# Expert phase: the two per-tile plan tables merged into one, and the second half of each w1 low-part cut moved from Vector to GpSimd

A Trainium2 kernel in raw Bass, reviewed for correctness before it was run.

## The reference

~~~python
import numpy as np
import jax
import jax.numpy as jnp
def _softmax(x, axis=-1):
    return jax.nn.softmax(x, axis=axis)
def _gelu(x):
    return jax.nn.gelu(x, approximate=True)
def _silu(x):
    return jax.nn.silu(x)
def _sigmoid(x):
    return jax.nn.sigmoid(x)
def _layernorm(x, axis=-1, eps=1e-05):
    m = jnp.mean(x, axis=axis, keepdims=True)
    v = jnp.var(x, axis=axis, keepdims=True)
    return (x - m) / jnp.sqrt(v + eps)
def _scatter_add(tgt, idx, src, axis=0):
    return tgt.at[idx].add(src)
def _segment_sum(src, seg, n):
    return jax.ops.segment_sum(src, seg, n)
kernel_name = 'mk_flamingo_gated_d1_seqx_r4_9675d2'
def setup_inputs(seed: int=0):
    np.random.seed(seed)
    _w = jnp.asarray
    def _rec_inputs():
        import jax
        import jax.numpy as jnp
        _rk = jax.random.key(seed)
        x = -0.0005146 + 1 * jax.random.normal(jax.random.fold_in(_rk, 1), (4, 1024, 256), jnp.float32)
        _lenS = 1024 - jax.random.randint(jax.random.fold_in(_rk, 7), (4,), 0, max(1, 1024 // 4) + 1, jnp.int32)
        _lenS2 = 64 - jax.random.randint(jax.random.fold_in(_rk, 8), (4,), 0, max(1, 64 // 4) + 1, jnp.int32)
        _ctx_768P = jax.random.normal(jax.random.fold_in(_rk, 11), (4, 16, 192), jnp.float32)
        _ctx_768c = jax.random.dirichlet(jax.random.fold_in(_rk, 511), 0.3 * jnp.ones((16,), jnp.float32), (4, 64))
        _ctx_768t = jnp.einsum('bsk,bkd->bsd', _ctx_768c, _ctx_768P)
        _ctx_768t = _ctx_768t * jax.lax.rsqrt(jnp.mean(jnp.square(_ctx_768t)) + 1e-12) * 0.953939
        ctx_768 = -0.00040386 + 0.999972 * (_ctx_768t + 0.3 * jax.random.normal(jax.random.fold_in(_rk, 611), (4, 64, 192), jnp.float32))
        _validS = jnp.arange(1024)[None, :] < _lenS[:, None]
        _validS2 = jnp.arange(64)[None, :] < _lenS2[:, None]
        _causal = jnp.tril(jnp.ones((1024, 1024), dtype=bool))
        mask_BxS2_bk0 = jnp.logical_not(jnp.broadcast_to(_validS2[:, :], (4, 64)))
        _g = jax.random.normal(jax.random.fold_in(_rk, 9001), (2, 1), jnp.float32)
        _g = jnp.sign(_g) * jnp.maximum(jnp.abs(_g), 1.0) + (_g == 0) * 1.0
        g_xattn = _g[0]
        g_ffn = _g[1]
        return (x, ctx_768, mask_BxS2_bk0, g_xattn, g_ffn)
    x, ctx_768, mask_BxS2_bk0, g_xattn, g_ffn = _rec_inputs()
    def _L0_xattn_setup():
        import jax, jax.numpy as jnp
        import numpy as np
        DIM_IN, DIM_LAT, DIM_HEAD = (192, 256, 64)
        INNER = max(DIM_LAT, DIM_IN)
        HEADS = INNER // DIM_HEAD
        SCALE = DIM_HEAD ** (-0.5)
        RMS_EPS = 1e-08
        LN_EPS = 1e-05
        def layernorm(x, g, b):
            mu = jnp.mean(x, axis=-1, keepdims=True)
            var = jnp.mean((x - mu) ** 2, axis=-1, keepdims=True)
            return (x - mu) * jax.lax.rsqrt(var + LN_EPS) * g + b
        def rmsnorm(x, gamma):
            norm = jnp.sqrt(jnp.sum(x * x, axis=-1, keepdims=True)) * x.shape[-1] ** (-0.5)
            return x / jnp.maximum(norm, RMS_EPS) * gamma
        key = jax.random.key(seed)
        ks = jax.random.split(key, 12)
        b, n, m = (4, 1024, 128)
        x = jax.random.normal(ks[0], (b, n, DIM_IN), jnp.float32)
        latents = jax.random.normal(ks[1], (b, m, DIM_LAT), jnp.float32)
        mask = jax.random.randint(ks[2], (b, n), 0, 2).astype(bool)
        s = lambda k, sh, fan: jax.random.normal(k, sh, jnp.float32) * fan ** (-0.5)
        return {'x': x, 'latents': latents, 'mask': mask, 'ln_x_g': jnp.ones((DIM_IN,), jnp.float32), 'ln_x_b': jnp.zeros((DIM_IN,), jnp.float32), 'ln_l_g': jnp.ones((DIM_LAT,), jnp.float32), 'ln_l_b': jnp.zeros((DIM_LAT,), jnp.float32), 'qn_g': jnp.ones((DIM_HEAD,), jnp.float32), 'kn_g': jnp.ones((DIM_HEAD,), jnp.float32), 'Wq': s(ks[3], (INNER, DIM_LAT), DIM_LAT), 'Wkv': s(ks[4], (2 * INNER, DIM_IN), DIM_IN), 'Wlkv': s(ks[5], (2 * INNER, DIM_LAT), DIM_LAT), 'Wo': s(ks[6], (DIM_LAT, INNER), INNER), 'bo': jnp.zeros((DIM_LAT,), jnp.float32)}
    _L0_xattn_all = _L0_xattn_setup()
    _L0_xattn_in = {k: v for k, v in _L0_xattn_all.items() if k in ('ln_x_g', 'ln_x_b', 'ln_l_g', 'ln_l_b', 'qn_g', 'kn_g', 'Wq', 'Wkv', 'Wlkv', 'Wo', 'bo')}
    del _L0_xattn_all
    def _L0_ffn_setup():
        import jax, jax.numpy as jnp
        import numpy as np
        EMBED_DIM = 256
        HIDDEN_DIM = 1024
        NUM_EXPERTS = 8
        TOP_K = 2
        key = jax.random.key(seed)
        ks = jax.random.split(key, 4)
        std1 = float(np.sqrt(2.0 / EMBED_DIM))
        std2 = float(np.sqrt(2.0 / HIDDEN_DIM))
        x = jax.random.normal(ks[0], (1, 512, EMBED_DIM), dtype=jnp.float32)
        w_router = jax.random.normal(ks[1], (EMBED_DIM, NUM_EXPERTS), dtype=jnp.float32) * 0.02
        w1 = jax.random.normal(ks[2], (NUM_EXPERTS, EMBED_DIM, HIDDEN_DIM), dtype=jnp.float32) * std1
        b1 = jnp.zeros((NUM_EXPERTS, HIDDEN_DIM), dtype=jnp.float32)
        w2 = jax.random.normal(ks[3], (NUM_EXPERTS, HIDDEN_DIM, EMBED_DIM), dtype=jnp.float32) * std2
        b2 = jnp.zeros((NUM_EXPERTS, EMBED_DIM), dtype=jnp.float32)
        return {'x': x, 'w_router': w_router, 'w1': w1, 'b1': b1, 'w2': w2, 'b2': b2}
    _L0_ffn_all = _L0_ffn_setup()
    _L0_ffn_in = {k: v for k, v in _L0_ffn_all.items() if k in ('w_router', 'w1', 'b1', 'w2', 'b2')}
    del _L0_ffn_all
    return {'x': x, 'ctx_768': ctx_768, 'mask_BxS2_bk0': mask_BxS2_bk0, 'g_xattn': g_xattn, 'g_ffn': g_ffn, 'L0_xattn_ln_x_g': _L0_xattn_in['ln_x_g'], 'L0_xattn_ln_x_b': _L0_xattn_in['ln_x_b'], 'L0_xattn_ln_l_g': _L0_xattn_in['ln_l_g'], 'L0_xattn_ln_l_b': _L0_xattn_in['ln_l_b'], 'L0_xattn_qn_g': _L0_xattn_in['qn_g'], 'L0_xattn_kn_g': _L0_xattn_in['kn_g'], 'L0_xattn_Wq': _L0_xattn_in['Wq'], 'L0_xattn_Wkv': _L0_xattn_in['Wkv'], 'L0_xattn_Wlkv': _L0_xattn_in['Wlkv'], 'L0_xattn_Wo': _L0_xattn_in['Wo'], 'L0_xattn_bo': _L0_xattn_in['bo'], 'L0_ffn_w_router': _L0_ffn_in['w_router'], 'L0_ffn_w1': _L0_ffn_in['w1'], 'L0_ffn_b1': _L0_ffn_in['b1'], 'L0_ffn_w2': _L0_ffn_in['w2'], 'L0_ffn_b2': _L0_ffn_in['b2']}
def reference(x, ctx_768, mask_BxS2_bk0, g_xattn, g_ffn, L0_xattn_ln_x_g, L0_xattn_ln_x_b, L0_xattn_ln_l_g, L0_xattn_ln_l_b, L0_xattn_qn_g, L0_xattn_kn_g, L0_xattn_Wq, L0_xattn_Wkv, L0_xattn_Wlkv, L0_xattn_Wo, L0_xattn_bo, L0_ffn_w_router, L0_ffn_w1, L0_ffn_b1, L0_ffn_w2, L0_ffn_b2):
    import jax
    import jax.numpy as jnp
    def _L0_xattn_ref(x, latents, mask, ln_x_g, ln_x_b, ln_l_g, ln_l_b, qn_g, kn_g, Wq, Wkv, Wlkv, Wo, bo):
        import jax, jax.numpy as jnp
        import numpy as np
        DIM_IN, DIM_LAT, DIM_HEAD = (192, 256, 64)
        INNER = max(DIM_LAT, DIM_IN)
        HEADS = INNER // DIM_HEAD
        SCALE = DIM_HEAD ** (-0.5)
        RMS_EPS = 1e-08
        LN_EPS = 1e-05
        def layernorm(x, g, b):
            mu = jnp.mean(x, axis=-1, keepdims=True)
            var = jnp.mean((x - mu) ** 2, axis=-1, keepdims=True)
            return (x - mu) * jax.lax.rsqrt(var + LN_EPS) * g + b
        def rmsnorm(x, gamma):
            norm = jnp.sqrt(jnp.sum(x * x, axis=-1, keepdims=True)) * x.shape[-1] ** (-0.5)
            return x / jnp.maximum(norm, RMS_EPS) * gamma
        b, n, _ = x.shape
        m = latents.shape[1]
        xn = layernorm(x, ln_x_g, ln_x_b)
        ln = layernorm(latents, ln_l_g, ln_l_b)
        q = ln @ Wq.T
        kv = jnp.concatenate([xn @ Wkv.T, ln @ Wlkv.T], axis=1)
        k, v = (kv[..., :INNER], kv[..., INNER:])
        split_heads = lambda t: t.reshape(t.shape[0], t.shape[1], HEADS, DIM_HEAD).transpose(0, 2, 1, 3)
        q, k, v = (split_heads(q), split_heads(k), split_heads(v))
        qn = rmsnorm(q, qn_g) * SCALE
        kn = rmsnorm(k, kn_g)
        attn = jnp.einsum('bhid,bhjd->bhij', qn, kn)
        full_mask = jnp.pad(mask, ((0, 0), (0, m)), constant_values=True)
        attn = jnp.where(full_mask[:, None, None, :], attn, -jnp.finfo(attn.dtype).max)
        attn = jax.nn.softmax(attn, axis=-1)
        out = jnp.einsum('bhij,bhjd->bhid', attn, v)
        out = out.transpose(0, 2, 1, 3).reshape(b, m, INNER)
        return out @ Wo.T + bo
    def _L0_ffn_ref(x, w_router, w1, b1, w2, b2):
        import jax, jax.numpy as jnp
        import numpy as np
        EMBED_DIM = 256
        HIDDEN_DIM = 1024
        NUM_EXPERTS = 8
        TOP_K = 2
        orig_shape = x.shape
        xf = x.reshape(-1, EMBED_DIM)
        logits = xf @ w_router
        probs = jax.nn.softmax(logits, axis=-1)
        topk_w, topk_idx = jax.lax.top_k(probs, TOP_K)
        mask = jax.nn.one_hot(topk_idx, NUM_EXPERTS, dtype=xf.dtype)
        weights = jnp.sum(topk_w[..., None] * mask, axis=1)
        h = jnp.einsum('te,ieh->tih', xf, w1) + b1
        h = jax.nn.gelu(h)
        out = jnp.einsum('tih,ihe->tie', h, w2) + b2
        out = jnp.sum(out * weights[..., None], axis=1)
        return out.reshape(orig_shape)
    x = x + jnp.tanh(g_xattn[0]) * _L0_xattn_ref(ctx_768, _layernorm(x, axis=-1), mask_BxS2_bk0, L0_xattn_ln_x_g, L0_xattn_ln_x_b, L0_xattn_ln_l_g, L0_xattn_ln_l_b, L0_xattn_qn_g, L0_xattn_kn_g, L0_xattn_Wq, L0_xattn_Wkv, L0_xattn_Wlkv, L0_xattn_Wo, L0_xattn_bo)
    x = x + jnp.tanh(g_ffn[0]) * _L0_ffn_ref(_layernorm(x, axis=-1), L0_ffn_w_router, L0_ffn_w1, L0_ffn_b1, L0_ffn_w2, L0_ffn_b2)
    return x
_drawn_inputs = setup_inputs
def setup_inputs(seed=0):
    import zlib
    import numpy as np
    out = dict(_drawn_inputs(seed))
    spreads = {'L0_xattn_ln_x_g': (1.0, 0.6),
     'L0_xattn_ln_x_b': (0.0, 0.764),
     'L0_xattn_ln_l_g': (1.0, 0.2),
     'L0_xattn_ln_l_b': (0.0, 0.1),
     'L0_xattn_qn_g': (1.0, 0.2),
     'L0_xattn_kn_g': (1.0, 0.2),
     'L0_xattn_bo': (0.0, 0.1),
     'L0_ffn_b1': (0.0, 0.347),
     'L0_ffn_b2': (0.0, 0.356)}
    factors = {'ctx_768': 2.919, 'L0_xattn_Wkv': 2.823}
    for name, (base, spread) in spreads.items():
        noise = np.random.default_rng([zlib.crc32(name.encode()), seed]).standard_normal(out[name].shape)
        drawn = base * np.exp(spread * noise) if base else spread * noise
        out[name] = jnp.asarray(drawn.astype(out[name].dtype))
    for name, factor in factors.items():
        out[name] = (out[name] * factor).astype(out[name].dtype)
    return out
~~~

## The kernel before

This version passed the check below.

Parts that the change does not touch are left out, as marked.

~~~python
from contextlib import ExitStack
import concourse.bass as bass
from concourse import mybir
F32 = mybir.dt.float32
F32R = mybir.dt.float32r
BF16 = mybir.dt.bfloat16
I32 = mybir.dt.int32
U8 = mybir.dt.uint8
ALU = mybir.AluOpType
ACT = mybir.ActivationFunctionType
AX = mybir.AxisListType.X
P = 128
def flamingo_gated_layer(nc, x, ctx_768, mask, g_xattn, g_ffn, ln_x_g, ln_x_b, ln_l_g, ln_l_b, qn_g, kn_g,
                         Wq, Wkv, Wlkv, Wo, bo, w_router, w1, b1, w2, b2, out):
    B, S, D = x.shape
    _, SC, DC = ctx_768.shape
    DH = qn_g.shape[0]
    H = Wq.shape[0] // DH
    NE = w_router.shape[1]
    HID = w1.shape[2]
    T = S // P
    NT = T + 1
    EC = D // P
    QK = 2 * H * DH
    HALF = S // 2
    HT = T // 2
    GROUPS_W = 6
    LATENT_GROUPS = 2 * EC
    GROUPS = LATENT_GROUPS + 2
    KT = NT
    NI = H * KT
    BLOCK = 32
    OUT_SLOTS = 3
    NP_RING = 3
    POOL_LO = (17, 19, 25, 27)
    AHEAD = 2
    EPS, RMS_EPS = 1e-5, 1e-8
    SCALE = float(DH) ** -0.5
    SAFE = 60.0
    TM = 256
    MH = TM // P
    NTOK = B * S
    REGION = NTOK + TM
    ROW = D + 2
    HC = HID // P
    NTILES = 2 * NTOK // TM + NE - 1
    routed = nc.dram_tensor("routed", (NE * REGION, ROW), F32).ap()
    total = nc.dram_tensor("total", (NTOK + TM, D), F32).ap()
    persistent = ExitStack()
    with persistent, nc.allow_non_contiguous_dma(reason="columns of parameters, a few bytes each"):
        pad_rows = persistent.enter_context(nc.sbuf_tensor("pad_rows", [P, MH, ROW], F32))
        pad_at = persistent.enter_context(nc.sbuf_tensor("pad_at", [P, NE], I32))
        tile_count = persistent.enter_context(nc.sbuf_tensor("tile_count", [P, 1], I32))
        tile_row = persistent.enter_context(nc.sbuf_tensor("tile_row", [P, NTILES], I32))
        tile_expert = persistent.enter_context(nc.sbuf_tensor("tile_expert", [P, NTILES], I32))
        tile_last = persistent.enter_context(nc.sbuf_tensor("tile_last", [P, NTILES], I32))
        b1_raw = persistent.enter_context(nc.sbuf_tensor("b1_raw", [P, HC], F32))
        b2_raw = persistent.enter_context(nc.sbuf_tensor("b2_raw", [P, D], F32))
        ident = persistent.enter_context(nc.sbuf_tensor("ident", [P, P], F32))
        xr = persistent.enter_context(nc.sbuf_tensor("xr", [P, T, D], F32))
        xn = persistent.enter_context(nc.sbuf_tensor("xn", [P, T, D], F32))
        Q1 = persistent.enter_context(nc.sbuf_tensor("Q1", [P, H, S], F32R))
        K1 = persistent.enter_context(nc.sbuf_tensor("K1", [P, H, S + P], F32R))
        flat = lambda a: a[:].rearrange("p a b -> p (a b)")
        w1_raw = flat(xr).rearrange("p (c h) -> p c h", c=EC)
        w2_raw = flat(xn).rearrange("p (c d) -> p c d", c=HC)
        w1_hi, w1_lo = (flat(Q1)[:, k * EC * HID:(k + 1) * EC * HID].rearrange("p (c h) -> p c h", c=EC) for k in range(2))
        w2_hi, w2_lo = (flat(K1)[:, k * HC * D:(k + 1) * HC * D].rearrange("p (c d) -> p c d", c=HC) for k in range(2))
        w1_parts = [tuple(w[:, :, k * HID // 2:(k + 1) * HID // 2] for w in (w1_raw, w1_hi, w1_lo)) for k in range(2)]
        w2_parts = [tuple(w[:, k * HC // 2:(k + 1) * HC // 2, :] for w in (w2_raw, w2_hi, w2_lo)) for k in range(2)]
        with ExitStack() as ctx:
            def sb(name, shape, dt=F32):
                return ctx.enter_context(nc.sbuf_tensor(name, shape, dt))
            def sem(name):
                return ctx.enter_context(nc.semaphore(name))
# ... lines 76 to 175 left out
            psS = [ctx.enter_context(nc.psum_tensor(f"psS{i}", [P, S], F32)) for i in range(2)]
            psO = [ctx.enter_context(nc.psum_tensor(f"psO{i}", [P, S], F32)) for i in range(2)]
# ... lines 178 to 248 left out
            NCONST = 16
            NPOOL = 17
            ROUTE = 21
            block = ctx.enter_context(nc.Block())
            def load_sequence(sp, b):
                sp.dma_start(xr[:], x[bass.ds(b, 1)].rearrange("a (t p) d -> p (a t) d", p=P)).then_inc(seq_loaded, 16)
                sp.dma_start(cr[:], ctx_768[bass.ds(b, 1)].rearrange("a s d -> (a s) d")).then_inc(seq_loaded, 16)
                sp.dma_start(mask_u8[:], mask[bass.ds(b, 1)].rearrange("a s -> s a")).then_inc(seq_loaded, 16)
            def store_tokens(sp, b):
                sp.wait_ge(x2_ready, b * T + T)
                sp.dma_start(total[bass.ds(b * S, S)].rearrange("(t p) d -> p t d", p=P), xb[:]).then_inc(x2_stored, 16)
            def value_slots(V, t, p):
                return V[0:p, t, :].rearrange("p (i s d) -> p i s d", i=H // 2, s=3)[:, :, 0:3:2, :]
            def halves(odd):
                return (slice(DH, P), slice(0, DH)) if odd else (slice(0, DH), slice(DH, P))
            def turned_heads(t, keep):
                ps, n = psS[t % 2], P if t < T else SC
                pairs = lambda c: ps[keep, c:c + H // 2 * n].rearrange("p (h n) -> p h n", h=H // 2)
                return pairs(0), pairs(H // 2 * P), slice(t * P, t * P + n)
            def wait_probabilities(eng, b, i):
                before = sum(k < i for k in POOL_LO)
                if i in POOL_LO:
                    eng.wait_ge(p_ready_pool, b * len(POOL_LO) + (before + 1))
                else:
                    eng.wait_ge(p_ready, b * (NI - len(POOL_LO)) + (i - before + 1))
            def probabilities_lo(eng, b, i):
                p = P if i % KT < T else SC
                eng.wait_ge(exp_done, b * NI + (i + 1))
                return eng.tensor_tensor(p_lo[i % NP_RING][0:p, :], p_f32[i % 2][0:p, :],
                                         p_hi[i % NP_RING][0:p, :].bitcast(F32), ALU.subtract)
            def normed_row(eng, b, t):
                if t == 0:
                    eng.wait_ge(rstd2_ready, b + 1)
                    eng.sem_inc(passed, 1)
                eng.tensor_scalar(rows[0][:, t, 0:D], xb[:, t, :], mv2[:, t, 0:1], rstd2[:, t:t + 1], ALU.subtract,
                                  ALU.mult).then_inc(y_ready, 1)
            def norm_group(g):
                if g >= LATENT_GROUPS:
# ... lines 287 to 311 left out
            def _(sp):
# ... lines 313 to 331 left out
                ):
                    sp.dma_start(dst, src).then_inc(consts_loaded, 16)
                sp.dma_start(b1_raw[:], b1[0].rearrange("(c p) -> p c", p=P)).then_inc(raw_loaded, 16)
                sp.dma_start(b2_raw[:], b2[0:1].to_broadcast([P, D])).then_inc(raw_loaded, 16)
                sp.wait_ge(zero_ready, 1)
                sp.dma_start(total[NTOK:NTOK + TM].rearrange("(t p) d -> p t d", p=P),
                             pad_rows[:, :, 0:D]).then_inc(dump_zeroed, 16)
                with sp.Fori(0, B - 1) as b:
                    sp.wait_ge(xn_ready, b * 3 + 3)
# ... lines 341 to 346 left out
                sp.wait_ge(xn_ready, B * 3)
                sp.dma_start(w1_raw, w1[0].rearrange("(c p) h -> p c h", p=P)).then_inc(raw_loaded, 16)
                store_tokens(sp, B - 1)
                sp.wait_ge(logits_done, B)
                sp.dma_start(w2_raw, w2[0].rearrange("(c p) d -> p c d", p=P)).then_inc(raw_loaded, 16)
                sp.wait_ge(pads_known, 1)
                for e in range(NE):
                    at = sp.value_load(pad_at[0:1, e:e + 1], min_val=0, max_val=NE * REGION - TM)
                    sp.dma_start(routed[bass.ds(at, TM)].rearrange("(m p) r -> p m r", p=P), pad_rows[:]).then_inc(pads_filled, 16)
                sp.wait_ge(pads_filled, 16 * NE)
                sp.wait_ge(x2_stored, 16 * B)
                sp.wait_ge(dump_zeroed, 16)
                sp.wait_ge(raw_loaded, 64)
            @block.gpsimd
            def _(pool):
# ... lines 362 to 369 left out
                for a, value in ((wst_c[:, :, DC:2 * P], 0.0), (cn[:, DC:2 * P], 0.0), (lc_hi[:, :, SC:P], 0.0), (lc_lo[:, :, SC:P], 0.0),
                                 (K1[:, :, S + SC:S + P], 0.0), (K2[:, :, S + SC:S + P], 0.0), (V_hi[:], 1.0), (V_lo[:], 0.0)):
                    pool.memset(a if a.dtype == F32 else a.bitcast(F32), value).then_inc(pool_const, 1)
                pool.iota(iota_i[:, 0:8], [[1, 8]], base=0, channel_multiplier=0).then_inc(iota_done, 1)
                pool.iota(iota_i[:, 8:16], [[P, 8]], base=0, channel_multiplier=1).then_inc(iota_done, 1)
# ... lines 375 to 544 left out
            def _(dve):
# ... lines 546 to 551 left out
                def norm_variance(b):
# ... lines 553 to 558 left out
                    dve.tensor_scalar(var_in[:, 0:T], mv[:, 0:T, 1], 1.0 + EPS, EPS * EPS, ALU.mult, ALU.add)
                    dve.tensor_scalar(var_in[0:SC, T:NT], mv[0:SC, T, 1:2], EPS, None, ALU.add).then_inc(var_ready, 1)
                def norm_rows(b, part):
                    if part == 0:
                        dve.wait_ge(rstd_ready, b + 1)
                        dve.tensor_scalar(cn[:, 0:DC], cr[:], mv[0:SC, T, 0:1], rstd[0:SC, T:NT], ALU.subtract,
                                          ALU.mult).then_inc(xn_ready, 1)
                    for t in range(part * HT, part * HT + HT):
                        ins = dve.tensor_scalar(xn[:, t, :], xr[:, t, :], mv[:, t, 0:1], rstd[:, t:t + 1], ALU.subtract, ALU.mult)
                    ins.then_inc(xn_ready, 1)
                NORM_STEPS = (17, 18, 19, 25, 27)
# ... lines 570 to 576 left out
                def mask_to_bias(b, first=False):
                    if not first:
                        dve.wait_ge(exp_done, b * NI)
                        dve.sem_inc(passed, 1)
                    dve.tensor_scalar(mask_bias[:], mask_u8[:], 3e38, -3e38, ALU.mult, ALU.add).then_inc(mask_cut, 1)
                    dve.wait_ge(mask_cut, b + 1)
                    dve.tensor_tensor(mask_bias[:], mask_bias[:], shift[0:SC, :], ALU.min).then_inc(mask_ready, 1)
                def norm_lo(b, g):
                    dve.wait_ge(ln_hi_ready, b * GROUPS + (g + 1))
                    src, hi, lo = norm_group(g)
                    dve.tensor_tensor(lo, src, hi.bitcast(F32), ALU.subtract).then_inc(ln_ready, 1)
                def front(b, with_last):
                    def mean_squares(t):
# ... lines 590 to 593 left out
                        dve.tensor_reduce(ss[0:p, t % 2, 0:n], sq[0:p, t % 2, 0:n * DH].rearrange("p (h d) -> p h d", d=DH),
                                          AX, ALU.add).then_inc(ss_ready, 1)
                        dve.wait_ge(ss_ready, b * NT + (t + 1))
                        dve.tensor_scalar(ssm[0:p, t % 2, 0:n], ss[0:p, t % 2, 0:n], 1.0 / DH, RMS_EPS * RMS_EPS, ALU.mult,
                                          ALU.max).then_inc(ssm_ready, 1)
                        v0 = QK if t < T else H * DH
                        dve.tensor_tensor(value_slots(V_lo, t, p),
                                          psO[t % 2][0:p, v0:v0 + H * DH].rearrange("p (i s d) -> p i s d", i=H // 2, s=2),
                                          value_slots(V_hi, t, p).bitcast(F32), ALU.subtract).then_inc(v_ready, 1)
                    def scale_heads(t):
                        p, n = (P, 8) if t < T else (SC, H)
# ... lines 605 to 638 left out
                def attention(b, between):
# ... lines 640 to 649 left out
                    def quotients(h, n):
# ... lines 651 to 656 left out
                        dve.tensor_tensor(attf[v0:v0 + DH, h // 2, cols], psO[h % 2][v0:v0 + DH, cols], den[v0:v0 + DH, cols],
                                          ALU.mult).then_inc(o_read, 1)
                    def attention_lo(c, n):
                        cols = slice(n * HALF, (n + 1) * HALF)
                        dve.wait_ge(att_hi_ready, b * 2 * EC + (2 * c + n + 1))
                        dve.tensor_tensor(att_lo[:, c, cols], attf[:, c, cols], att_hi[:, c, cols].bitcast(F32),
                                          ALU.subtract).then_inc(att_ready, 1)
                    for i in range(NI):
                        if i not in POOL_LO:
# ... lines 666 to 680 left out
                def residual(b, t):
# ... lines 682 to 684 left out
                    dve.scalar_tensor_tensor(out=xb[:, t, :], in0=out_psum(t), scalar=gate[:, 0:1], in1=xb[:, t, :],
                                             op0=ALU.mult, op1=ALU.add).then_inc(x2_ready, 1)
                def second_stats(b, t):
                    dve.wait_ge(x2_ready, b * T + (t + 1))
                    dve.bn_stats(st2[:, t, :], xb[:, t, :]).then_inc(st2_ready, 1)
                def second_variance(b):
# ... lines 691 to 695 left out
                    dve.wait_ge(mv2_ready, b + 1)
                    dve.tensor_scalar(var2[:], mv2[:, :, 1], EPS, None, ALU.add).then_inc(var2_ready, 1)
                wide = lambda a: a.unsqueeze(2).to_broadcast([P, T, NE])
                experts = expert_id[:].unsqueeze(1).to_broadcast([P, T, NE])
# ... lines 700 to 729 left out
                def router_rows(b):
                    then_step = stepper(b, 17)
                    dve.tensor_tensor(chosen[:].rearrange("p (t e) -> p t e", t=T), hot[:, 0], hot[:, 1],
                                      ALU.add).then_inc(chosen_ready, 1)
                    for k in range(2):
                        dve.tensor_scalar(rows[k][:, :, D:D + 1].rearrange("p t a -> p (t a)"), token_id[:], 0.0, None, ALU.add)
# ... lines 736 to 739 left out
                def router_slots(b):
                    then_step = stepper(b, 18)
                    dve.wait_ge(rank_done, b + 1)
                    for t in range(T):
                        dve.tensor_tensor(base[:, t + 1, :], base[:, t, :], psO[1][:, HALF + t * NE:HALF + (t + 1) * NE],
                                          ALU.add).then_inc(base_ready, 1)
                        dve.wait_ge(base_ready, b * (T + 2) + (t + 1))
                    then_step(dve.tensor_tensor(slot[:], psO[1][:, 0:T * NE].rearrange("p (t e) -> p t e", t=T), base[:, 0:T, :], ALU.add))
                    then_step(dve.tensor_tensor(slot[:], slot[:], region0[:].unsqueeze(1).to_broadcast([P, T, NE]), ALU.add))
                    then_step(dve.tensor_tensor(slot_hot[:], hot[:], slot[:].unsqueeze(1).to_broadcast([P, 2, T, NE]), ALU.mult))
                    dve.tensor_reduce(slot_f[:], slot_hot[:], AX, ALU.add).then_inc(base_ready, 1)
                    dve.wait_ge(base_ready, b * (T + 2) + T + 1)
                    dve.tensor_copy(base[:, 0, :], base[:, T, :]).then_inc(base_ready, 1)
# ... lines 753 to 769 left out
                dve.tensor_copy(tile_id[:], tile_i[:])
                dve.tensor_scalar(region0[:], iota_i[:, 0:8], float(REGION), None, ALU.mult).then_inc(dve_const, 1)
                for g, (src, hi, lo) in enumerate(weight_groups()):
                    dve.wait_ge(w_hi_ready, g + 1)
                    dve.tensor_tensor(lo, src, hi.bitcast(F32), ALU.subtract).then_inc(w_ready, 1)
                norm_part(0, 3)
                norm_part(0, 4)
                dve.wait_ge(consts_loaded, 16 * NCONST)
                dve.tensor_tensor(qg_row[:], qg_row[:], kg_row[:], ALU.mult).then_inc(dve_const, 1)
                dve.scalar_tensor_tensor(out=gqk[:], in0=qg[:], scalar=SCALE, in1=kg[:], op0=ALU.mult,
                                         op1=ALU.mult).then_inc(dve_const, 1)
                dve.wait_ge(dve_const, 2)
                dve.tensor_reduce(shift[:], qg_row[:], AX, ALU.max, apply_absolute_value=True).then_inc(dve_const, 1)
                dve.wait_ge(gate_ready, 1)
                dve.tensor_scalar(tbo[:], bo_row[:], gate[:, 0:1], None, ALU.mult).then_inc(dve_const, 1)
                dve.wait_ge(dve_const, 4)
                dve.tensor_scalar(shift[:], shift[:], -SCALE * DH, SAFE, ALU.mult, ALU.add).then_inc(dve_const, 1)
                dve.wait_ge(dve_const, 6)
                dve.tensor_scalar(shift[:], shift[:], 0.0, None, ALU.min).then_inc(dve_const, 1)
# ... lines 789 to 791 left out
                dve.tensor_scalar(pad_rows[:, :, D:D + 1].rearrange("p m a -> p (m a)"), iota_i[:, 8:8 + MH],
                                  float(NTOK), None, ALU.add).then_inc(dve_const, 1)
                mask_to_bias(0, first=True)
                for g in range(LATENT_GROUPS):
# ... lines 796 to 832 left out
                plan_step = [0]
                def then_plan(ins):
                    plan_step[0] += 1
                    ins.then_inc(plan_ready, 1)
# ... lines 837 to 839 left out
                count = base[:, 0, :]
                dve.tensor_tensor(pad_at[:], count, region0[:], ALU.add).then_inc(pads_known, 1)
                then_plan(dve.tensor_scalar(tiles_i[:], count, float(TM - 1), None, ALU.add))
                then_plan(dve.tensor_scalar(tiles_i[:], tiles_i[:], TM.bit_length() - 1, None, ALU.arith_shift_right))
# ... lines 844 to 846 left out
                for e in range(1, NE):
                    then_plan(dve.tensor_tensor(ends[:, e:e + 1], ends[:, e - 1:e], tiles[:, e:e + 1], ALU.add))
                then_plan(dve.tensor_tensor(begun[:], wide_e(tile_id[:]), wide_t(ends[:]), ALU.is_ge))
                then_plan(dve.tensor_tensor(jumped[:], begun[:], wide_t(jump[:]), ALU.mult))
                then_plan(dve.tensor_reduce(row_f[:], jumped[:], AX, ALU.add))
                then_plan(dve.scalar_tensor_tensor(out=row_f[:], in0=tile_id[:], scalar=float(TM), in1=row_f[:], op0=ALU.mult,
                                                   op1=ALU.add))
                dve.tensor_copy(tile_row[:], row_f[:])
                dve.tensor_reduce(expert_f[:], begun[:, :, 0:NE - 1], AX, ALU.add)
                then_plan(dve.tensor_scalar(tile_id[:], tile_id[:], 1.0, None, ALU.add))
                then_plan(dve.tensor_tensor(begun[:], wide_e(tile_id[:]), wide_t(ends[:]), ALU.is_equal))
                then_plan(dve.tensor_reduce(last_f[:], begun[:, :, 0:NE - 1], AX, ALU.add))
                dve.tensor_copy(tile_expert[:], expert_f[:])
                dve.tensor_copy(tile_count[:], ends[:, NE - 1:NE])
                then_plan(dve.tensor_copy(tile_last[:], last_f[:]))
                for k, (raw, hi, lo) in enumerate(w1_parts + w2_parts):
                    dve.wait_ge(first_hi_ready, k + 1)
                    dve.tensor_tensor(lo, raw, hi.bitcast(F32), ALU.subtract).then_inc(first_cut, 1)
            @block.tensor
            def _(pe):
                pe.wait_ge(ident_ready, 2)
                pe.wait_ge(pool_const, NPOOL)
                pe.wait_ge(weights_loaded, 64)
                rows_qk = [wst_q[:, 0], wst_q[:, 1], wst_l[:, 0], wst_l[:, 1]]
                rows_v = [wst_l[:, 2], wst_l[:, 3]]
                turned = [(psS[0], c * HALF + j * P, rows_qk[j][:, c * P:(c + 1) * P], c) for c in range(EC) for j in range(4)]
                turned += [(psS[1], c * D + j * P, rows_v[j][:, c * P:(c + 1) * P], 2) for c in range(EC) for j in range(2)]
# ... lines 874 to 895 left out
                def front(b, with_router):
                    def turn_context():
# ... lines 898 to 901 left out
                        for c in range(2):
                            pe.transpose(psS[0][:, c * HALF:c * HALF + SC], cn[:, c * P:(c + 1) * P], ident[0:SC, 0:SC]).then_inc(xT_done, 1)
                    def project(t):
                        if t in (0, HT, T):
# ... lines 906 to 1016 left out
                attention(0, False)
                with pe.Fori(1, B) as b:
                    turn_latents(b)
                    project_out(b - 1)
                    front(b, True)
                    attention(b, True)
                project_out(B - 1)
                for hb in range(2):
                    pe.wait_ge(x2_ready, B * T)
                    turn_rows(B - 1, hb)
                logits(B - 1)
                ranks(B - 1)
        experts_phase(nc, (tile_count, tile_row, tile_expert, tile_last), pad_rows, ident,
                      (b1_raw, b2_raw, w1_raw, w2_raw), ((w1_hi, w1_lo), (w2_hi, w2_lo)), (w1_parts, w2_parts),
                      w1, b1, w2, b2, routed, total, out)
def experts_phase(nc, plan, pad_rows, ident, raw, cut_weights, parts, w1, b1, w2, b2, routed, total, out):
    NE, D, HID = w1.shape
    EC, HC = D // P, HID // P
    MH, ROW = pad_rows.shape[1:]
    TM = MH * P
    REGION = routed.shape[0] // NE
    NTOK = REGION - TM
    NQ = HC // 2
    tile_count, tile_row, tile_expert, tile_last = plan
    b1_raw, b2_raw, w1_raw, w2_raw = raw
    w1_parts, w2_parts = parts
    (w1_hi, w1_lo), (w2_hi, w2_lo) = cut_weights
    NTILES = tile_row.shape[1]
    with ExitStack() as ctx:
        def sb(name, shape, dt=F32):
            return ctx.enter_context(nc.sbuf_tensor(name, shape, dt))
        def sem(name):
            return ctx.enter_context(nc.semaphore(name))
        b1_col = sb("b1_col", [P, HC])
        b2_row = sb("b2_row", [P, D])
        xrow = sb("xrow", [P, MH, ROW])
# ... lines 1053 to 1062 left out
        psH = [ctx.enter_context(nc.psum_tensor(f"psH{i}", [P, 2 * TM], F32)) for i in range(NQ)]
        psX = ctx.enter_context(nc.psum_tensor("psX", [P, EC, TM], F32))
        psY = [ctx.enter_context(nc.psum_tensor(f"psY{i}", [P, 512], F32)) for i in range(MH)]
        x_loaded = sem("x_loaded")
        xT_done = sem("xT_done2")
        meta_taken = sem("meta_taken")
        meta_moved = sem("meta_moved")
        xT_hi_ready = sem("xT_hi_ready")
        xT_ready = sem("xT_ready")
        raw_loaded = sem("raw_loaded2")
        w_hi_ready = sem("w_hi_ready2")
        w1_ready = sem("w1_ready")
        w2_ready = sem("w2_ready")
        w_cut = sem("w_cut")
        b1_taken = sem("b1_taken")
        h_done = sem("h_done")
        gelu_done = sem("gelu_done")
        g_hi_ready = sem("g_hi_ready")
        g_ready = sem("g_ready")
        y_done = sem("y_done")
        y_read = sem("y_read")
        y_ready = sem("y_ready2")
        added = sem("added")
        rows_free = sem("rows_free")
        out_stored = sem("out_stored")
        passed = sem("passed2")
        PARTS = len(w1_parts) + len(w2_parts)
        def is_last(eng, t):
            return eng.value_load(tile_last[0:1, bass.ds(t, 1)], min_val=0, max_val=1) > 0
        def count_of(eng):
            return eng.value_load(tile_count[0:1, 0:1], min_val=1, max_val=NTILES)
        def expert_of(eng, t):
            return eng.value_load(tile_expert[0:1, bass.ds(t, 1)], min_val=0, max_val=NE - 1)
        block = ctx.enter_context(nc.Block())
        @block.sync
        def _(sp):
            def load(t):
                row = sp.value_load(tile_row[0:1, bass.ds(t, 1)], min_val=0, max_val=NE * REGION - TM)
                sp.wait_ge(xT_done, t + 1)
                sp.wait_ge(meta_taken, t + 1)
                sp.dma_start(xrow[:], routed[bass.ds(row, TM)].rearrange("(m p) r -> p m r", p=P)).then_inc(x_loaded, 16)
            load(0)
            tiles = count_of(sp)
            with sp.Fori(1, NTILES) as t, sp.If(t < tiles):
                load(t)
            sp.wait_ge(x_loaded, tiles * 16)
            sp.sem_inc(passed, 1)
            sp.wait_ge(added, tiles * 32)
            sp.dma_start(out.rearrange("b s d -> (b s) d"), total[0:NTOK]).then_inc(out_stored, 16)
            sp.wait_ge(out_stored, 16)
        @block.gpsimd
        def _(pool):
            pool.sem_inc(rows_free, 1)
            def load_expert(e):
                pool.dma_start(w1_raw, w1[bass.ds(e, 1)].rearrange("a (c p) h -> p (a c) h", p=P)).then_inc(raw_loaded, 16)
                pool.dma_start(w2_raw, w2[bass.ds(e, 1)].rearrange("a (c p) d -> p (a c) d", p=P)).then_inc(raw_loaded, 16)
                pool.dma_start(b1_raw[:], b1[bass.ds(e, 1)].rearrange("a (c p) -> p (a c)", p=P)).then_inc(raw_loaded, 16)
                pool.dma_start(b2_raw[:], b2[bass.ds(e, 1)].to_broadcast([P, D])).then_inc(raw_loaded, 16)
            pool.wait_ge(w_cut, 1)
            pool.wait_ge(b1_taken, 1)
            pool.wait_ge(x_loaded, 16)
            load_expert(1)
            tiles = count_of(pool)
            with pool.Fori(0, NTILES) as t, pool.If(t < tiles):
                pool.wait_ge(y_ready, t + 1)
                pool.sem_inc(passed, 1)
                for m in range(MH):
                    pool.indirect_dma_start(total, bass.IndirectOffsetOnAxis(ap=token_i[:, m:m + 1], axis=0), y_out[:, m, :],
                                            None, bounds_check=NTOK + TM - 1, compute_op=ALU.add).then_inc(added, 16)
                pool.wait_ge(added, t * 32 + 32)
                pool.sem_inc(rows_free, 1)
                with pool.If(is_last(pool, t)):
                    e = expert_of(pool, t)
                    with pool.If(e < NE - 2):
                        pool.wait_ge(w_cut, e + 2)
                        pool.wait_ge(b1_taken, e + 2)
                        pool.sem_inc(passed, 1)
                        load_expert(nc.s_assert_within(e + 2, 0, NE - 1, skip_runtime_bounds_check_because="the If around it holds it"))
        @block.scalar
        def _(act):
            act.sem_inc(gelu_done, HC)
            def turned_hi(t):
                act.wait_ge(xT_done, t + 2)
                act.activation(xT_hi[:], psX[:], ACT.Copy).then_inc(xT_hi_ready, 1)
            act.activation(b1_col[:], b1_raw[:], ACT.Copy).then_inc(b1_taken, 1)
            turned_hi(0)
            act.wait_ge(b1_taken, 1)
            tiles = count_of(act)
            with act.Fori(0, NTILES) as t, act.If(t < tiles):
                last, e = is_last(act, t), expert_of(act, t)
                for c in range(HC):
                    q = c // 2
                    if c % 2 == 0:
                        act.wait_ge(h_done, t * HC + (c + 2))
                        act.wait_ge(g_ready, t * NQ + (q - 1 + NQ))
                    act.activation(g32[:, q % 2, (c % 2) * TM:(c % 2 + 1) * TM], psH[q][:, (c % 2) * TM:(c % 2 + 1) * TM],
                                   ACT.Gelu_apprx_tanh, bias=b1_col[:, c:c + 1]).then_inc(gelu_done, 1)
                with act.If(t + 1 < tiles):
                    turned_hi(t + 1)
                with act.If(last):
                    act.wait_ge(raw_loaded, e * 64 + 64)
                    for raw, hi, _ in w1_parts:
                        act.activation(hi, raw, ACT.Copy).then_inc(w_hi_ready, 1)
                    act.wait_ge(gelu_done, t * HC + 2 * HC)
                    act.sem_inc(passed, 1)
                    act.activation(b1_col[:], b1_raw[:], ACT.Copy).then_inc(b1_taken, 1)
                    act.wait_ge(y_done, t * MH + MH)
                    for raw, hi, _ in w2_parts:
                        act.activation(hi, raw, ACT.Copy).then_inc(w_hi_ready, 1)
                    act.wait_ge(b1_taken, e + 2)
                    act.sem_inc(passed, 1)
        @block.vector
        def _(dve):
            dve.sem_inc(meta_taken, 1)
            dve.sem_inc(g_ready, NQ)
            dve.sem_inc(y_read, 1)
            def turned_lo(t):
                dve.wait_ge(xT_hi_ready, t + 1)
                dve.tensor_tensor(xT_lo[:], psX[:], xT_hi[:].bitcast(F32), ALU.subtract).then_inc(xT_ready, 1)
            def take_meta(t):
                dve.wait_ge(x_loaded, t * 16 + 16)
                dve.tensor_copy(meta_next[:], xrow[:, :, D:ROW]).then_inc(meta_taken, 1)
            def cut(parts, first, ready):
                for k, (raw, hi, lo) in enumerate(parts):
                    dve.wait_ge(w_hi_ready, first + (k + 1))
                    dve.tensor_tensor(lo, raw, hi.bitcast(F32), ALU.subtract).then_inc(ready, 1)
            def results(t):
                for m in range(MH):
                    dve.wait_ge(y_done, t * MH + (m + 1))
                    ins = dve.tensor_tensor(y1[:, m, :], psY[m][:, 0:D], b2_row[:], ALU.add)
                ins.then_inc(y_read, 1)
                dve.wait_ge(rows_free, t + 1)
                dve.tensor_copy(token_i[:], meta_now[:, :, 0])
                dve.wait_ge(y_read, t + 2)
                for m in range(MH):
                    ins = dve.tensor_scalar(y_out[:, m, :], y1[:, m, :], meta_now[:, m, 1:2], None, ALU.mult)
                ins.then_inc(y_ready, 1)
            dve.sem_inc(w1_ready, 2)
            dve.sem_inc(w2_ready, 2)
            dve.tensor_copy(b2_row[:], b2_raw[:]).then_inc(w_cut, 1)
            turned_lo(0)
            take_meta(0)
            dve.wait_ge(w_cut, 1)
            tiles = count_of(dve)
            with dve.Fori(0, NTILES) as t, dve.If(t < tiles):
                last, e = is_last(dve, t), expert_of(dve, t)
                for q in range(NQ):
                    dve.wait_ge(gelu_done, t * HC + (2 * q + 2 + HC))
                    g = g32[:, q % 2, :].rearrange("p (c n) -> p c n", c=2)
                    dve.tensor_copy(g_hi[:, 2 * q:2 * q + 2, :], g).then_inc(g_hi_ready, 1)
                    dve.wait_ge(g_hi_ready, t * NQ + (q + 1))
                    dve.tensor_tensor(g_lo[:, 2 * q:2 * q + 2, :], g, g_hi[:, 2 * q:2 * q + 2, :].bitcast(F32),
                                      ALU.subtract).then_inc(g_ready, 1)
                dve.wait_ge(meta_taken, t + 2)
                dve.tensor_copy(meta_now[:], meta_next[:]).then_inc(meta_moved, 1)
                dve.wait_ge(meta_moved, t + 1)
                dve.sem_inc(passed, 1)
                with dve.If(t + 1 < tiles):
                    turned_lo(t + 1)
                    take_meta(t + 1)
                with dve.If(last):
                    cut(w1_parts, e * PARTS, w1_ready)
                    results(t)
                    cut(w2_parts, e * PARTS + len(w1_parts), w2_ready)
                    dve.tensor_copy(b2_row[:], b2_raw[:]).then_inc(w_cut, 1)
                    dve.wait_ge(w_cut, e + 2)
                    dve.sem_inc(passed, 1)
                with dve.Else():
                    dve.sem_inc(w1_ready, 2)
                    dve.sem_inc(w2_ready, 2)
                    results(t)
        @block.tensor
        def _(pe):
            pe.sem_inc(xT_done, 1)
            def turn(t):
                pe.wait_ge(x_loaded, t * 16 + 16)
                for c in range(EC):
                    for m in range(MH):
                        ins = pe.transpose(psX[:, c, m * P:(m + 1) * P], xrow[:, m, c * P:(c + 1) * P], ident[:])
                ins.then_inc(xT_done, 1)
            def first_layer(t):
                pe.wait_ge(xT_ready, t + 1)
                for c in range(HC):
                    q = c // 2
                    if c % (HC // 2) == 0:
                        pe.wait_ge(w1_ready, t * 2 + (c // (HC // 2) + 1))
                    if c % 2 == 0:
                        pe.wait_ge(gelu_done, t * HC + (2 * q + 2))
                    o = psH[q][:, (c % 2) * TM:(c % 2 + 1) * TM]
                    f = slice(c * P, (c + 1) * P)
                    parts = [p for k in range(EC) for p in ((w1_hi[:, k, f], xT_hi[:, k, :]), (w1_hi[:, k, f], xT_lo[:, k, :]),
                                                            (w1_lo[:, k, f], xT_hi[:, k, :]))]
                    for n, (l, r) in enumerate(parts):
                        ins = pe.matmul(o, l, r, start=(n == 0), stop=(n == len(parts) - 1))
                    ins.then_inc(h_done, 1)
            def second_layer(t):
                pe.wait_ge(y_read, t + 1)
                for q in range(NQ):
                    if q % (NQ // 2) == 0:
                        pe.wait_ge(w2_ready, t * 2 + (q // (NQ // 2) + 1))
                    pe.wait_ge(g_ready, t * NQ + (q + 1 + NQ))
                    for m in range(MH):
# ... lines 1265 to 1278 left out
_INS = ['x', 'ctx_768', 'mask_BxS2_bk0', 'g_xattn', 'g_ffn', 'L0_xattn_ln_x_g', 'L0_xattn_ln_x_b', 'L0_xattn_ln_l_g',
        'L0_xattn_ln_l_b', 'L0_xattn_qn_g', 'L0_xattn_kn_g', 'L0_xattn_Wq', 'L0_xattn_Wkv', 'L0_xattn_Wlkv', 'L0_xattn_Wo',
        'L0_xattn_bo', 'L0_ffn_w_router', 'L0_ffn_w1', 'L0_ffn_b1', 'L0_ffn_w2', 'L0_ffn_b2']
def kernel(**inputs):
# ... lines 1283 to 1287 left out
    for name in _INS:
        a = np.ascontiguousarray(inputs[name])
        arrays[f"in_{name}"] = a
        args.append(nc.dram_tensor(f"in_{name}", a.shape, mybir.dt.from_np(a.dtype), kind="ExternalInput").ap())
    shape = inputs["x"].shape
    out = nc.dram_tensor("out", shape, F32, kind="ExternalOutput").ap()
# ... lines 1294 to 1297 left out
~~~

## The change

The per-tile tables `tile_expert` and `tile_last` become one, `tile_switch`. It holds the number of the next expert on the last tile of an expert and 0 elsewhere, so each engine loads one value per tile. At an expert switch the Vector engine cuts only the first half of the new w1 low part, while GpSimd cuts the second half beside it and reports on a new semaphore, `w1_pool_ready`. Vector also copies `b2_row` before the w2 cut, and the prefetch of the following expert waits for the readers of the raw weights on both engines.

~~~diff
--- before.py
+++ after.py
@@ -51,10 +51,9 @@
         pad_rows = persistent.enter_context(nc.sbuf_tensor("pad_rows", [P, MH, ROW], F32))
         pad_at = persistent.enter_context(nc.sbuf_tensor("pad_at", [P, NE], I32))
         tile_count = persistent.enter_context(nc.sbuf_tensor("tile_count", [P, 1], I32))
         tile_row = persistent.enter_context(nc.sbuf_tensor("tile_row", [P, NTILES], I32))
-        tile_expert = persistent.enter_context(nc.sbuf_tensor("tile_expert", [P, NTILES], I32))
-        tile_last = persistent.enter_context(nc.sbuf_tensor("tile_last", [P, NTILES], I32))
+        tile_switch = persistent.enter_context(nc.sbuf_tensor("tile_switch", [P, NTILES], I32))
         b1_raw = persistent.enter_context(nc.sbuf_tensor("b1_raw", [P, HC], F32))
         b2_raw = persistent.enter_context(nc.sbuf_tensor("b2_raw", [P, D], F32))
         ident = persistent.enter_context(nc.sbuf_tensor("ident", [P, P], F32))
         xr = persistent.enter_context(nc.sbuf_tensor("xr", [P, T, D], F32))
@@ -855,11 +854,11 @@
                 dve.tensor_reduce(expert_f[:], begun[:, :, 0:NE - 1], AX, ALU.add)
                 then_plan(dve.tensor_scalar(tile_id[:], tile_id[:], 1.0, None, ALU.add))
                 then_plan(dve.tensor_tensor(begun[:], wide_e(tile_id[:]), wide_t(ends[:]), ALU.is_equal))
                 then_plan(dve.tensor_reduce(last_f[:], begun[:, :, 0:NE - 1], AX, ALU.add))
-                dve.tensor_copy(tile_expert[:], expert_f[:])
                 dve.tensor_copy(tile_count[:], ends[:, NE - 1:NE])
-                then_plan(dve.tensor_copy(tile_last[:], last_f[:]))
+                then_plan(dve.scalar_tensor_tensor(out=tile_switch[:], in0=expert_f[:], scalar=1.0, in1=last_f[:], op0=ALU.add,
+                                                   op1=ALU.mult))
                 for k, (raw, hi, lo) in enumerate(w1_parts + w2_parts):
                     dve.wait_ge(first_hi_ready, k + 1)
                     dve.tensor_tensor(lo, raw, hi.bitcast(F32), ALU.subtract).then_inc(first_cut, 1)
             @block.tensor
@@ -1025,9 +1024,9 @@
                     pe.wait_ge(x2_ready, B * T)
                     turn_rows(B - 1, hb)
                 logits(B - 1)
                 ranks(B - 1)
-        experts_phase(nc, (tile_count, tile_row, tile_expert, tile_last), pad_rows, ident,
+        experts_phase(nc, (tile_count, tile_row, tile_switch), pad_rows, ident,
                       (b1_raw, b2_raw, w1_raw, w2_raw), ((w1_hi, w1_lo), (w2_hi, w2_lo)), (w1_parts, w2_parts),
                       w1, b1, w2, b2, routed, total, out)
 def experts_phase(nc, plan, pad_rows, ident, raw, cut_weights, parts, w1, b1, w2, b2, routed, total, out):
     NE, D, HID = w1.shape
@@ -1036,9 +1035,9 @@
     TM = MH * P
     REGION = routed.shape[0] // NE
     NTOK = REGION - TM
     NQ = HC // 2
-    tile_count, tile_row, tile_expert, tile_last = plan
+    tile_count, tile_row, tile_switch = plan
     b1_raw, b2_raw, w1_raw, w2_raw = raw
     w1_parts, w2_parts = parts
     (w1_hi, w1_lo), (w2_hi, w2_lo) = cut_weights
     NTILES = tile_row.shape[1]
@@ -1071,8 +1070,9 @@
         xT_ready = sem("xT_ready")
         raw_loaded = sem("raw_loaded2")
         w_hi_ready = sem("w_hi_ready2")
         w1_ready = sem("w1_ready")
+        w1_pool_ready = sem("w1_pool_ready")
         w2_ready = sem("w2_ready")
         w_cut = sem("w_cut")
         b1_taken = sem("b1_taken")
         h_done = sem("h_done")
@@ -1086,14 +1086,12 @@
         rows_free = sem("rows_free")
         out_stored = sem("out_stored")
         passed = sem("passed2")
         PARTS = len(w1_parts) + len(w2_parts)
-        def is_last(eng, t):
-            return eng.value_load(tile_last[0:1, bass.ds(t, 1)], min_val=0, max_val=1) > 0
+        def next_expert(eng, t):
+            return eng.value_load(tile_switch[0:1, bass.ds(t, 1)], min_val=0, max_val=NE - 1)
         def count_of(eng):
             return eng.value_load(tile_count[0:1, 0:1], min_val=1, max_val=NTILES)
-        def expert_of(eng, t):
-            return eng.value_load(tile_expert[0:1, bass.ds(t, 1)], min_val=0, max_val=NE - 1)
         block = ctx.enter_context(nc.Block())
         @block.sync
         def _(sp):
             def load(t):
@@ -1112,8 +1110,9 @@
             sp.wait_ge(out_stored, 16)
         @block.gpsimd
         def _(pool):
             pool.sem_inc(rows_free, 1)
+            pool.sem_inc(w1_pool_ready, 1)
             def load_expert(e):
                 pool.dma_start(w1_raw, w1[bass.ds(e, 1)].rearrange("a (c p) h -> p (a c) h", p=P)).then_inc(raw_loaded, 16)
                 pool.dma_start(w2_raw, w2[bass.ds(e, 1)].rearrange("a (c p) d -> p (a c) d", p=P)).then_inc(raw_loaded, 16)
                 pool.dma_start(b1_raw[:], b1[bass.ds(e, 1)].rearrange("a (c p) -> p (a c)", p=P)).then_inc(raw_loaded, 16)
@@ -1123,34 +1122,43 @@
             pool.wait_ge(x_loaded, 16)
             load_expert(1)
             tiles = count_of(pool)
             with pool.Fori(0, NTILES) as t, pool.If(t < tiles):
+                expert = next_expert(pool, t)
+                with pool.If(expert > 0):
+                    pool.wait_ge(w_hi_ready, expert * PARTS + len(w1_parts))
+                    raw, hi, lo = w1_parts[1]
+                    pool.tensor_tensor(lo, raw, hi.bitcast(F32), ALU.subtract).then_inc(w1_pool_ready, 1)
+                with pool.Else():
+                    pool.sem_inc(w1_pool_ready, 1)
                 pool.wait_ge(y_ready, t + 1)
                 pool.sem_inc(passed, 1)
                 for m in range(MH):
                     pool.indirect_dma_start(total, bass.IndirectOffsetOnAxis(ap=token_i[:, m:m + 1], axis=0), y_out[:, m, :],
                                             None, bounds_check=NTOK + TM - 1, compute_op=ALU.add).then_inc(added, 16)
                 pool.wait_ge(added, t * 32 + 32)
                 pool.sem_inc(rows_free, 1)
-                with pool.If(is_last(pool, t)):
-                    e = expert_of(pool, t)
-                    with pool.If(e < NE - 2):
-                        pool.wait_ge(w_cut, e + 2)
-                        pool.wait_ge(b1_taken, e + 2)
+                with pool.If(expert > 0):
+                    with pool.If(expert < NE - 1):
+                        pool.wait_ge(w1_pool_ready, t + 2)
+                        pool.wait_ge(w2_ready, t * 2 + 4)
                         pool.sem_inc(passed, 1)
-                        load_expert(nc.s_assert_within(e + 2, 0, NE - 1, skip_runtime_bounds_check_because="the If around it holds it"))
+                        pool.wait_ge(w_cut, expert + 1)
+                        pool.wait_ge(b1_taken, expert + 1)
+                        pool.sem_inc(passed, 1)
+                        load_expert(nc.s_assert_within(expert + 1, 0, NE - 1, skip_runtime_bounds_check_because="the If around it holds it"))
         @block.scalar
         def _(act):
             act.sem_inc(gelu_done, HC)
+            act.sem_inc(w_hi_ready, PARTS)
             def turned_hi(t):
                 act.wait_ge(xT_done, t + 2)
                 act.activation(xT_hi[:], psX[:], ACT.Copy).then_inc(xT_hi_ready, 1)
             act.activation(b1_col[:], b1_raw[:], ACT.Copy).then_inc(b1_taken, 1)
             turned_hi(0)
             act.wait_ge(b1_taken, 1)
             tiles = count_of(act)
             with act.Fori(0, NTILES) as t, act.If(t < tiles):
-                last, e = is_last(act, t), expert_of(act, t)
                 for c in range(HC):
                     q = c // 2
                     if c % 2 == 0:
                         act.wait_ge(h_done, t * HC + (c + 2))
@@ -1158,19 +1166,20 @@
                     act.activation(g32[:, q % 2, (c % 2) * TM:(c % 2 + 1) * TM], psH[q][:, (c % 2) * TM:(c % 2 + 1) * TM],
                                    ACT.Gelu_apprx_tanh, bias=b1_col[:, c:c + 1]).then_inc(gelu_done, 1)
                 with act.If(t + 1 < tiles):
                     turned_hi(t + 1)
-                with act.If(last):
-                    act.wait_ge(raw_loaded, e * 64 + 64)
+                expert = next_expert(act, t)
+                with act.If(expert > 0):
+                    act.wait_ge(raw_loaded, expert * 64)
                     for raw, hi, _ in w1_parts:
                         act.activation(hi, raw, ACT.Copy).then_inc(w_hi_ready, 1)
                     act.wait_ge(gelu_done, t * HC + 2 * HC)
                     act.sem_inc(passed, 1)
                     act.activation(b1_col[:], b1_raw[:], ACT.Copy).then_inc(b1_taken, 1)
                     act.wait_ge(y_done, t * MH + MH)
                     for raw, hi, _ in w2_parts:
                         act.activation(hi, raw, ACT.Copy).then_inc(w_hi_ready, 1)
-                    act.wait_ge(b1_taken, e + 2)
+                    act.wait_ge(b1_taken, expert + 1)
                     act.sem_inc(passed, 1)
         @block.vector
         def _(dve):
             dve.sem_inc(meta_taken, 1)
@@ -1196,17 +1205,16 @@
                 dve.wait_ge(y_read, t + 2)
                 for m in range(MH):
                     ins = dve.tensor_scalar(y_out[:, m, :], y1[:, m, :], meta_now[:, m, 1:2], None, ALU.mult)
                 ins.then_inc(y_ready, 1)
-            dve.sem_inc(w1_ready, 2)
+            dve.sem_inc(w1_ready, 1)
             dve.sem_inc(w2_ready, 2)
             dve.tensor_copy(b2_row[:], b2_raw[:]).then_inc(w_cut, 1)
             turned_lo(0)
             take_meta(0)
             dve.wait_ge(w_cut, 1)
             tiles = count_of(dve)
             with dve.Fori(0, NTILES) as t, dve.If(t < tiles):
-                last, e = is_last(dve, t), expert_of(dve, t)
                 for q in range(NQ):
                     dve.wait_ge(gelu_done, t * HC + (2 * q + 2 + HC))
                     g = g32[:, q % 2, :].rearrange("p (c n) -> p c n", c=2)
                     dve.tensor_copy(g_hi[:, 2 * q:2 * q + 2, :], g).then_inc(g_hi_ready, 1)
@@ -1219,17 +1227,18 @@
                 dve.sem_inc(passed, 1)
                 with dve.If(t + 1 < tiles):
                     turned_lo(t + 1)
                     take_meta(t + 1)
-                with dve.If(last):
-                    cut(w1_parts, e * PARTS, w1_ready)
+                expert = next_expert(dve, t)
+                with dve.If(expert > 0):
+                    cut(w1_parts[0:1], expert * PARTS, w1_ready)
                     results(t)
-                    cut(w2_parts, e * PARTS + len(w1_parts), w2_ready)
                     dve.tensor_copy(b2_row[:], b2_raw[:]).then_inc(w_cut, 1)
-                    dve.wait_ge(w_cut, e + 2)
+                    cut(w2_parts, expert * PARTS + len(w1_parts), w2_ready)
+                    dve.wait_ge(w_cut, expert + 1)
                     dve.sem_inc(passed, 1)
                 with dve.Else():
-                    dve.sem_inc(w1_ready, 2)
+                    dve.sem_inc(w1_ready, 1)
                     dve.sem_inc(w2_ready, 2)
                     results(t)
         @block.tensor
         def _(pe):
@@ -1244,9 +1253,9 @@
                 pe.wait_ge(xT_ready, t + 1)
                 for c in range(HC):
                     q = c // 2
                     if c % (HC // 2) == 0:
-                        pe.wait_ge(w1_ready, t * 2 + (c // (HC // 2) + 1))
+                        pe.wait_ge(w1_pool_ready if c else w1_ready, t + 1)
                     if c % 2 == 0:
                         pe.wait_ge(gelu_done, t * HC + (2 * q + 2))
                     o = psH[q][:, (c % 2) * TM:(c % 2 + 1) * TM]
                     f = slice(c * P, (c + 1) * P)
~~~

## The check

The check is the build for the chip, then a run in the instruction-level simulator with its race detector on. The run must end, and the outputs must be finite and agree with the reference within bounds. The ways it can end:

A. it passes
B. a data race: two accesses to the same memory (SBUF, PSUM or DRAM) that nothing orders, a PSUM bank conflict among them
C. a semaphore race: a wait that different increments can meet, or an increment or clear that is not ordered with a wait and can change what the wait sees
D. deadlock or hang: instructions wait on each other for ever, whether the build finds the cycle, the simulator stops, or the run times out
E. NaN or inf turns up in an output or on the way
F. wrong values: finite, but they differ from the reference by more than the check allows
G. a read of memory that was never written or still holds another tile's data, or an access out of bounds
H. the build refuses the kernel: no space, an operand or instruction that the hardware rules do not allow, or a check of the builder such as low-precision accumulation
I. the chip stops the program with an error

## The review, before the run

**Plan.** `tile_switch` is `(expert_f + 1) * last_f`. `last_f` covers only `ends[0:NE-1]`, so values are 0 or 1..7, as `next_expert` declares. `expert_f` and `last_f` both precede a `then_plan` step, and the final step is still counted. The conversion to I32 is exact. Safe.

**w_hi_ready.** It starts at PARTS = 4. The switch to expert k raises it from 4k to 4k+2 (w1), then 4k+4 (w2). Vector waits 4k+1 for w1 part 0 and 4k+3, 4k+4 for w2. GpSimd waits 4k+2. Correct.

**raw_loaded, b1_taken, w_cut.** `expert * 64` equals the old `e * 64 + 64`, and `expert + 1` equals `e + 2`. The load index `expert + 1` is the old `e + 2`. Safe.

**b2_row copy moved.** The wait `y_read, t + 2` precedes the copy, so the old row has been read. `b2_raw` is loaded because act waited for all 64 before the first w1 part that Vector has already awaited. Safe.

**w2_ready.** It starts at 2 and gains 2 per trip, so GpSimd's `t * 2 + 4` means both cuts of trip t. `w_cut` no longer covers those cuts. The next trip's `dve.wait_ge(meta_moved, t + 1)` and `sem_inc(passed, 1)` come before the Else's `sem_inc(w2_ready, 2)`, and Vector finishes in order. Safe.

**w1_ready.** It starts at 1 and gains 1 per trip; PE waits t+1. The cut precedes the copy that raises `w_cut`, which is awaited in every switch. Safe.

**w1 memory.** Act writes `w1_hi` only after the last `h_done` of tile t. GpSimd's write to `w1_lo` follows through `w_hi_ready`, after PE's old reads. Before a prefetch overwrites `w1_raw`, GpSimd waits `w1_pool_ready, t + 2`, `w2_ready`, `w_cut` and `b1_taken`. Every raw reader is covered.

**w1_pool_ready, the place of least trust.** It starts at 1 and each trip adds 1. PE waits t+1 before c = 4, so the totals match. The increments come from two kinds of instruction. A switch raises it when `pool.tensor_tensor(...)` completes; any other trip raises it with a bare `pool.sem_inc(w1_pool_ready, 1)`. The Trainium skill's PSUM page says semaphore ops run on the sequencer, which waits for earlier engine work to be dispatched and not finished.

A switch with expert 1..6 is fenced by `pool.wait_ge(w1_pool_ready, t + 2)`. That line stands inside `with pool.If(expert < NE - 1)`, so the switch to expert 7 skips it. Take that switch at t = 40. The subtraction should raise the semaphore from 41 to 42, and trip 41 takes the Else and adds one by the sequencer. PE waits for 42 before the second half of tile 41.

In between, GpSimd waits only for `y_ready` 41 and `added` 1312. `y_ready` depends on Vector, which needed only the first w1 high part. `added` counts DMA completions, not the subtraction. No semaphore therefore says the subtraction is done before the bare increment. That increment can satisfy PE's wait for 42 while `w1_lo` is still being written. Simulated timing will probably have the subtraction finish early, so values would be right; an ordering check can still object. If the detector takes a GpSimd increment as following earlier GpSimd completions, the kernel passes.

**Deadlock.** PE's second half of tile t needs GpSimd to begin trip t-1, hence the scatter of t-2 to finish. That scatter needs only results of t-2. A prefetch waits on its own trip's Vector and act work, which do not wait for that prefetch. No cycle.

**Build and numerics.** GpSimd already writes such differences through `probabilities_lo`, the operands are in SBUF, and the subtraction is the same. One semaphore is added and one small tensor removed.

Chances: A 37, B 7, C 48, D 3, E 0, F 2, G 1, H 2, I 0.

Forecast: C

## The result

The version failed with a semaphore race.

~~~text
SemaphoreRace: Pool (I-4520) increments semaphore 180:w1_pool_ready from 31 to 32 and is not ordered after PE (I-4907)'s wait for it >= 31, which can be met by Pool (I-4518) (incremented it to 31) and also by this update: on hardware the wait may pass after either.
~~~

## The repair

A later version passed the same check. Against the failing version:

~~~diff
--- before.py
+++ after.py
@@ -1123,18 +1123,19 @@
             load_expert(1)
             tiles = count_of(pool)
             with pool.Fori(0, NTILES) as t, pool.If(t < tiles):
                 expert = next_expert(pool, t)
                 with pool.If(expert > 0):
                     pool.wait_ge(w_hi_ready, expert * PARTS + len(w1_parts))
                     raw, hi, lo = w1_parts[1]
                     pool.tensor_tensor(lo, raw, hi.bitcast(F32), ALU.subtract).then_inc(w1_pool_ready, 1)
                 with pool.Else():
+                    pool.wait_ge(h_done, t * HC + HC)
                     pool.sem_inc(w1_pool_ready, 1)
                 pool.wait_ge(y_ready, t + 1)
                 pool.sem_inc(passed, 1)
                 for m in range(MH):
                     pool.indirect_dma_start(total, bass.IndirectOffsetOnAxis(ap=token_i[:, m:m + 1], axis=0), y_out[:, m, :],
                                             None, bounds_check=NTOK + TM - 1, compute_op=ALU.add).then_inc(added, 16)
                 pool.wait_ge(added, t * 32 + 32)
                 pool.sem_inc(rows_free, 1)
                 with pool.If(expert > 0):
~~~

## Why

The fault is in the counting of `w1_pool_ready`. The prologue `pool.sem_inc(w1_pool_ready, 1)` makes it 1, and each GpSimd trip adds one, so trip t raises it from t+1 to t+2. PE waits for t+1 before the second half of tile t's first layer: `pe.wait_ge(w1_pool_ready if c else w1_ready, t + 1)`.

By that count, PE's wait for >= 31 belongs to tile 30. The increment to 31 belongs to trip 29, and the one from 31 to 32 to trip 30.

Inside the loop only two instructions raise the semaphore. One is the subtraction, `pool.tensor_tensor(lo, raw, hi.bitcast(F32), ALU.subtract).then_inc(w1_pool_ready, 1)`. The other is the Else's bare `pool.sem_inc(w1_pool_ready, 1)`. The message names two different instructions. Read in code order, I-4518 is the subtraction, so trip 29 switches expert, and I-4520 is the Else increment of trip 30.

The subtraction raises the count when it completes. The bare increment is a sequencer operation and need not wait for that. Between the two, GpSimd waits for `y_ready` and `added`, and neither stands for the subtraction. Vector's `results(t)` comes after `cut(w1_parts[0:1], expert * PARTS, w1_ready)`, which needs only the first w1 high part, and `added` counts the scatter.

So the bare increment could be the one that takes the count from 30 to 31. PE would then pass with the second half of `w1_lo` unfinished. This is the message's "the wait may pass after either".

After a switch to experts 1 to 6, `pool.wait_ge(w1_pool_ready, t + 2)` closes this gap, because GpSimd waits there for its own subtraction. That line stands under `with pool.If(expert < NE - 1)`, so the switch to expert 7 skips it. Trip 29 fits that switch: NTILES is 2 * 4096 / 256 + 7 = 39, and the last expert's tiles stand at the end of the plan. The plan itself is not printed, so this is an inference.

If the tool stops at its first finding, the late count supports this reading. Trip 0's update, if trip 0 takes the Else, is not ordered after PE's tile 0 wait either, yet it drew no report. Successive bare increments therefore seem accepted, and the unfenced mix of subtraction and bare increment is what was refused.

The repair is one line, `pool.wait_ge(h_done, t * HC + HC)` before the bare increment. PE raises `h_done` HC times per tile, and the last rises of tile t come after its wait for `w1_pool_ready` >= t+1. The update of trip t therefore follows that wait. In trip 30 this also proves the subtraction of trip 29 done, since only it can have given PE the 31.

The If branch needs no such line. The subtraction follows `w_hi_ready`, which act raises after all of tile t's gelus, and these waited for `h_done`.

This cures the ordering and does not merely silence the check. It closes no cycle, because tile t's first layer needs, of this semaphore, only the increments up to that of trip t-1. It should cost GpSimd nothing, because the next line waits for `y_ready, t + 1`, which comes after tile t's second layer.

Moving `pool.wait_ge(w1_pool_ready, t + 2)` out to `with pool.If(expert > 0)` should also order the two increments; not run. The evidence does not settle whether the detector would accept that form.

## On a chip

The Trainium skill's PSUM page says a sequencer-only increment can fire while an earlier engine instruction is still in flight; if the subtraction were still in flight here, PE would multiply by stale or half-written `w1_lo` on the first tile of the last expert. The code puts a scatter and its wait for `added` between the two, so the subtraction would probably be finished by then; no run on a chip is shown.

## The review in hindsight

The forecast and the cause were right. The deciding step was: "That line stands inside `with pool.If(expert < NE - 1)`, so the switch to expert 7 skips it." The review had first separated the two kinds of increment, and after this step it checked that neither `y_ready` nor `added` covers the subtraction. It also expected the subtraction to finish early in simulated time, which agrees with the message: I-4518 made the 31.

One real flaw is the worked example, "Take that switch at t = 40". With NTOK = 4096 and TM = 256, `NTILES = 2 * NTOK // TM + NE - 1` is 39, so neither trip 40 nor tile 41 exists. The mechanism does not depend on the number; the message counts out to trips 29 and 30.

## What to carry to other kernels

When one semaphore is raised on some trips by an engine instruction's completion and on others by a bare increment, equal totals are not enough. Check that each bare increment is ordered after the preceding completion, or after the wait which that completion serves. If a fence does this, see whether every branch reaches it, above all the last trip or last case that skips the prefetch. When work moves to another engine, look for the waits that gave this order on the old one.
